# A change to a kernel

A Trainium2 kernel in raw Bass. Each change is traced through the code before it is run; then its result is given, and at the end why.

## The inputs

From the reference program:

~~~python
kernel_name = 'mk_decoder_postln_d2_seqx_r4_71c440'
~~~

The reference program's inputs, by name, type and shape:

~~~text
x: float32 [8, 256, 256]
ctx_768: float32 [8, 77, 192]
L0_attn_W_delta: float32 [256, 256]
L0_attn_b_delta: float32 [256]
L0_attn_W_value: float32 [256, 256]
L0_attn_b_value: float32 [256]
L0_xattn_Wq: float32 [256, 256]
L0_xattn_bq: float32 [256]
L0_xattn_Wk: float32 [256, 192]
L0_xattn_bk: float32 [256]
L0_xattn_Wv: float32 [256, 192]
L0_xattn_bv: float32 [256]
L0_ffn_Wg: float32 [256, 8]
L0_ffn_W_in: float32 [8, 256, 1024]
L0_ffn_W_out: float32 [8, 512, 256]
L1_attn_q_weight: float32 [256, 16, 16]
L1_attn_v_weight: float32 [256, 16, 16]
L1_attn_out_w: float32 [256, 256]
L1_attn_out_b: float32 [256]
L1_xattn_Wq: float32 [256, 256]
L1_xattn_bq: float32 [256]
L1_xattn_Wk: float32 [192, 256]
L1_xattn_bk: float32 [256]
L1_xattn_Wv: float32 [192, 256]
L1_xattn_bv: float32 [256]
L1_ffn_expert_weights: float32 [64, 256, 256]
L1_ffn_hyperplanes: float32 [256, 6]
~~~

## The kernel

This version passes the check below. Parts that the changes do not touch are left out, as marked.

~~~python
from contextlib import ExitStack
import numpy as np
import concourse.bass as bass
import concourse.mybir as mybir
F32 = mybir.dt.float32
BF16 = mybir.dt.bfloat16
I32 = mybir.dt.int32
ALU = mybir.AluOpType
ACT = mybir.ActivationFunctionType
AX = mybir.AxisListType
P = 128
B = 8
T = 256
D = 256
DC = D // P
S = B * T
NT = S // P
TK = 77
CD = 192
CK = CD // 2
E0 = 8
F0 = 512
CAP = 640
ET = CAP // P
NST = E0 * ET
HALF = CAP // 2
NH = 16
HD = 16
NB6 = 6
EPS = 1e-5
BIG = 8192.0
_CF = {}
_n = 0
for _name, _w in (("ident", P), ("bmask", P), ("iota", P), ("w8", NT * E0), ("smask", 2 * NT * E0),
                  ("acon", 2 * NT), ("pcol", 1), ("sel0", P), ("ones", P), ("w6", 2 * NB6), ("p6", 2 * NB6),
                  ("negh", 2)):
    _CF[_name] = (_n, _n + _w)
    _n += _w
CFW = _n
def shape_constants():
    c = np.zeros((P, CFW), np.float32)
    def put(name, v):
        a, b = _CF[name]
        c[:, a:b] = v
    put("ident", np.eye(P))
    put("bmask", np.kron(np.eye(P // HD), np.ones((HD, HD))) * HD ** -0.5)
    put("iota", np.arange(P)[None, :])
    put("w8", np.tile(E0 - np.arange(E0), NT)[None, :])
# ... lines 49 to 57 left out
    put("w6", np.tile(NB6 - np.arange(NB6), 2)[None, :])
    put("p6", np.tile(2.0 ** np.arange(NB6), 2)[None, :])
    put("negh", -0.5)
    return c
def program(nc, A, out, Y, X2):
    ctx = ExitStack()
    with ctx:
        def sb(name, shape, dt=F32):
            return ctx.enter_context(nc.sbuf_tensor("sb_" + name, shape, dt))
        def sem(name):
            return ctx.enter_context(nc.semaphore(name))
        cf = sb("cf", [P, CFW])
        C = {k: cf[:, a:b] for k, (a, b) in _CF.items()}
        ident = C["ident"]
        ltri = sb("ltri", [P, P], BF16)
        onesb = sb("onesb", [P, P], BF16)
        xt = sb("xt", [P, NT, D])
        wdv = sb("wdv", [P, 2 * DC * D])
        wd, wv = (wdv[:, i * DC * D:(i + 1) * DC * D].rearrange("p (c n) -> p c n", c=DC) for i in range(2))
# ... lines 77 to 79 left out
        G = [a[:].rearrange("p (c n) -> p c n", c=DC) for a in Ga]
# ... lines 81 to 88 left out
        hyp = sb("hyp", [P, DC, NB6])
        big = sb("big", [P, 21504])
        def view(a, c, n=None, parts=P):
            return big[0:parts, a:a + c * n].rearrange("p (c n) -> p c n", c=c)
        kf = view(10240, DC, B * TK)
        wk = [view(11520 + l * 512, 2, D, CK + 1) for l in range(2)]
# ... lines 95 to 100 left out
        cx = view(16384, 2, B * TK, CK + 1)
        zero = big[:, 20480:21504]
        xf = big[:, 0:4096].rearrange("p (c t) -> p c t", c=DC)
        WI, WO = 2048, 1024
        win = [big[:, 4096 + i * 3072:4096 + i * 3072 + 2048].rearrange("p (c f) -> p c f", c=DC) for i in range(2)]
        wou = [big[:, 4096 + i * 3072 + 2048:4096 + (i + 1) * 3072].rearrange("p (c f) -> p c f", c=F0 // P) for i in range(2)]
        inpT = [big[:, 10240 + i * 1280:10240 + (i + 1) * 1280].rearrange("p (j n) -> p j n", j=ET) for i in range(2)]
        inpF = [big[:, 12800 + i * 1280:12800 + (i + 1) * 1280].rearrange("p (c n) -> p c n", c=DC) for i in range(2)]
        hid = big[:, 15360:15360 + 2560].rearrange("p (c n) -> p c n", c=F0 // P)
        ge = [big[:, 17920 + i * 320:17920 + (i + 1) * 320] for i in range(2)]
        oe = [big[:, 18560 + i * 256:18560 + (i + 1) * 256] for i in range(4)]
        rA = big[:, 0:4096]
        qa = big[:, 0:2048].rearrange("p (t n) -> p t n", t=B)
        ua = big[:, 2048:4096].rearrange("p (t n) -> p t n", t=B)
        ua2 = big[:, 4096:6144].rearrange("p (t n) -> p t n", t=B)
        qa2 = big[:, 6144:8192].rearrange("p (t n) -> p t n", t=B)
        dif = big[:, 8192:8192 + 7168]
        att = [big[:, 15360 + i * 1024:15360 + (i + 1) * 1024] for i in range(2)]
        prod = [big[:, 17408 + i * 2048:17408 + (i + 1) * 2048].rearrange("p (s n) -> p s n", s=B) for i in range(2)]
        ph = sb("ph", [P, 4 * DC * T])
        th, a1, dv1, hs = (ph[:, i * DC * T:(i + 1) * DC * T].rearrange("p (c n) -> p c n", c=DC) for i in range(4))
        y1 = [sb(f"y1{i}", [P, DC, T]) for i in range(2)]
        xs = [sb(f"xs{i}", [P, 2, D]) for i in range(2)]
        xsf = [sb(f"xsf{i}", [P, DC, T]) for i in range(2)]
        x2f = [sb(f"x2f{i}", [P, DC, T]) for i in range(2)]
        vb = [sb(f"vb{i}", [P, DC, T]) for i in range(1)][0]
        pr = [sb(f"pr{i}", [P, 2, TK]) for i in range(2)]
        pt = [sb(f"pt{i}", [TK, T]) for i in range(2)]
        y2 = [sb(f"y2{i}", [P, 2, D]) for i in range(2)]
# ... lines 130 to 137 left out
        bk = [ctx.enter_context(nc.psum_tensor(f"bank{i}", [P, 512], F32)) for i in range(8)]
        sems = {}
        def q(name):
            if name not in sems:
                sems[name] = sem(name)
            return sems[name]
        NSETUP = 27
        def tiles_of(m):
            g, i = m // 4, m % 4
            return [2 * (2 * i) + g, 2 * (2 * i + 1) + g]
# ... lines 148 to 161 left out
        rt = sb("rt", [P, 12, 2 * NB6])
        rz = sb("rz", [P, B, NH])
        zz = sb("zz", [P, B, NH])
        bh = sb("bh", [P, 2, DC])
        y6b, y3 = x2f, y1
        xbs = sb("xbs", [P, 2, D])
        dsq = sb("dsq", [P, 28, NH])
        rMb_t = sb("rMb", [P, 2 * NT * E0], BF16)
        rMb = rMb_t[:]
        ohl = ph[:].bitcast(BF16).rearrange("p (n c) -> p n c", n=2 * NT)
        ohh = big[:, 18560:20480].bitcast(BF16).rearrange("p (n c) -> p n c", n=2 * NT)
        sb_small = sb("small", [P, 12, 2 * NT])
        sb_tab = big[:, 3328:3568]
        block = ctx.enter_context(nc.Block())
        @block.sync
        def _(sp):
            xr = A["xT"].rearrange("(c p) t -> p c t", p=P)
            sp.dma_start(xf[:, :, 0:T], xr[:, :, 0:T]).then_inc(q("in_x0"), 16)
            sp.dma_start(wv, A["Wv"].rearrange("(c p) e -> p c e", p=P)).then_inc(q("in_a"), 16)
            sp.dma_start(bdv[:], A["bdv"]).then_inc(q("in_a"), 16)
            sp.dma_start(xf[:, :, T:2 * T], xr[:, :, T:2 * T]).then_inc(q("in_x1"), 16)
            sp.dma_start(xf[:, :, 2 * T:], xr[:, :, 2 * T:]).then_inc(q("in_x2"), 16)
            for l in range(2):
                sp.dma_start(wvx[l][0:CK, :, :], A[f"Wvx{l}"].rearrange("(c p) e -> p c e", p=CK)).then_inc(q("in_k"), 16)
                sp.dma_start(wvx[l][CK:CK + 1, 1, :], A[f"bvx{l}"]).then_inc(q("in_k"), 16)
                sp.dma_start(wq[l], A[f"Wq{l}"].rearrange("(c p) e -> p c e", p=P)).then_inc(q("in_k"), 16)
                sp.dma_start(bq[l][:], A[f"bq{l}"]).then_inc(q("in_k"), 16)
            sp.dma_start(wg[:], A["Wg"].rearrange("(c p) e -> p c e", p=P)).then_inc(q("in_k"), 16)
            for n, w in (("qw", qw), ("qwT", qwT), ("vw", vw), ("woT", woT)):
                sp.dma_start(w[:, :, :], A[n].rearrange("(c p) e -> p c e", p=P)).then_inc(q("in_w"), 16)
            sp.dma_start(obr[:], A["obr"]).then_inc(q("in_w"), 16)
            sp.dma_start(hyp[:], A["hyp"].rearrange("(p j) k -> p j k", j=DC)).then_inc(q("in_w"), 16)
            sp.wait_ge(q("zero"), 1)
            yz = Y.rearrange("(p r) n -> p (r n)", p=P)
            for i in range(8):
                sp.dma_start(yz[:, i * 1024:(i + 1) * 1024], zero).then_inc(q("yz"), 16)
            def load_expert(e):
                if e >= 2:
                    sp.wait_ge(q("mm2"), ET * (e - 1))
                sp.dma_start(win[e % 2], A["W_in"][e].rearrange("(c p) f -> p c f", p=P)).then_inc(q(f"in_e{e % 2}"), 16)
                sp.dma_start(wou[e % 2], A["W_out"][e].rearrange("(c p) f -> p c f", p=P)).then_inc(q(f"in_e{e % 2}"), 16)
            load_expert(0)
            load_expert(1)
            for b in range(B):
                sp.wait_ge(q("n2"), b + 1)
                sp.dma_start(X2[b * T:(b + 1) * T, :].rearrange("(h p) n -> p h n", p=P), xt[:, 2 * b:2 * b + 2, :]).then_inc(q("x2d"), 16)
            for e in range(2, E0):
                load_expert(e)
            for m in range(8):
                if m == 0:
                    for r in range(4):
                        sp.wait_ge(q(f"sc{r}"), 16 * NST // 4)
                    sp.wait_ge(q("yz"), 128)
                if m >= 2:
                    sp.wait_ge(q("y3"), m - 1)
                for h, n in enumerate(tiles_of(m)):
                    src = Y.rearrange("(k n p) d -> n p k d", k=2, p=P)[n]
                    sp.dma_start(yb[m % 2][:, h, :, :], src).then_inc(q(f"yl{m % 2}"), 16)
            for m in range(8):
                sp.wait_ge(q("n6"), m + 1)
                for h, n in enumerate(tiles_of(m)):
                    sp.dma_start(out[n // 2, (n % 2) * P:(n % 2 + 1) * P, :], y6[m % 2][:, h, :]).then_inc(q(f"od{m % 2}"), 16)
            for r in range(2):
                sp.wait_ge(q(f"od{r}"), 128)
        @block.gpsimd
        def _(pool):
            pool.memset(zero, 0.0).then_inc(q("zero"), 1)
            def power(k, m):
                pool.wait_ge(q(f"ve{k}"), m + 1)
                pool.tensor_tensor(rs[k][:, m % 2, :], ve[k][:, m % 2, :], C["negh"], ALU.pow).then_inc(q(f"rs{k}"), 1)
            pool.wait_ge(q("in_c"), 48)
            for s in range(B + 2):
                if 1 <= s <= B:
                    power(0, s - 1)
                if s < B:
                    pool.wait_ge(q("th"), s + 1)
                    if s >= 1:
                        pool.wait_ge(q("scan"), s)
                    pool.tensor_scalar(a1, th, -0.5, 0.5, ALU.mult, ALU.add).then_inc(q("a1"), 1)
                if s >= 2:
                    power(1, s - 2)
            pool.wait_ge(q("bdE"), 1)
            for c in range(DC):
                i = pool.tensor_tensor(bd[:, c, :], bd[:, c, :], C["bmask"], ALU.mult)
            i.then_inc(q("bd"), 1)
            def gather(e):
                if e == 0:
                    pool.wait_ge(q("idx"), 1)
                    pool.wait_ge(q("bqP"), 4)
                    pool.wait_ge(q("x2d"), 16 * B)
                if e >= 2:
                    pool.wait_ge(q("ttr"), ET * (e - 1))
                for j in range(ET):
                    pool.indirect_dma_start(out=inpT[e % 2][:, j, :], out_offset=None, in_=X2[:, :],
                                            in_offset=bass.IndirectOffsetOnAxis(ap=idx[:, 0, e * ET + j:e * ET + j + 1], axis=0)
                                            ).then_inc(q(f"ga{e % 2}{j}"), 16)
            def scatter(e):
                for j in range(ET):
                    n = e * ET + j
                    if n == 0:
                        pool.wait_ge(q("yz"), 128)
                    pool.wait_ge(q("oe"), n + 1)
                    pool.indirect_dma_start(out=Y[:, :], out_offset=bass.IndirectOffsetOnAxis(ap=idx[:, 1, n:n + 1], axis=0),
                                            in_=oe[n % 4], in_offset=None, bounds_check=2 * S - 1, oob_is_err=False
                                            ).then_inc(q(f"sc{n % 4}"), 16)
            gather(0)
            for e in range(E0):
                if e + 1 < E0:
                    gather(e + 1)
                scatter(e)
            def chunk_weights(m):
                for h in range(2):
                    n = 2 * m + h
                    pool.wait_ge(q("widx"), m + 1)
                    if n >= 2:
                        pool.wait_ge(q("ws"), n - 1)
                    for k in range(2):
                        pool.indirect_dma_start(out=we[n % 2][:, k, :], out_offset=None, in_=A["EW"],
                                                in_offset=bass.IndirectOffsetOnAxis(ap=widx[m % 2][:, 2 * h + k:2 * h + k + 1], axis=0)
                                                ).then_inc(q(f"we{n % 2}"), 16)
            def subtract(m):
                g, i = m // 4, m % 4
                t = 2 * i
                if t == 0:
                    return
                pool.wait_ge(q("que"), 2 * m + 1)
                if m >= 1:
                    pool.wait_ge(q("ds"), m)
                Q = (qa, qa2)[g]
                pool.tensor_tensor(dif[:, 0:t * D].rearrange("p (s n) -> p s n", s=t), Q[:, t:t + 1, :].to_broadcast([P, t, D]), Q[:, 0:t, :],
                                   ALU.subtract).then_inc(q("difP"), 1)
            def add_bias(s):
                if s >= 1:
                    pool.wait_ge(q("y4"), s)
                pool.wait_ge(q("n3"), s + 1)
                for h, n in enumerate(tiles_of(s)):
                    i = pool.tensor_tensor(xbs[:, h, :], xt[:, n, :], obr[:], ALU.add)
                i.then_inc(q("xb"), 1)
            def sum_weights(b):
                for h in range(2):
                    n = 2 * b + h
                    pool.wait_ge(q(f"we{n % 2}"), 32 * (b + 1))
                    if n >= 2:
                        pool.wait_ge(q("fm"), n - 1)
                    pool.tensor_tensor(ws[n % 2], we[n % 2][:, 0, :], we[n % 2][:, 1, :], ALU.add).then_inc(q("ws"), 1)
            for f in range(5):
                if f < 5:
                    power(2, f)
                if f >= 1:
                    subtract(f - 1)
            for s in range(8 + 5):
                if s < 8:
                    add_bias(s)
                if 4 <= s <= 11:
                    sum_weights(s - 4)
                if 2 <= s <= 9:
                    power(4, s - 2)
                if 3 <= s <= 10:
                    chunk_weights(s - 3)
                if s < 8:
                    power(3, s)
                if 4 <= s <= 11:
                    power(5, s - 4)
                if s < 4:
                    subtract(s + 4)
                if s < 3:
                    power(2, s + 5)
        @block.scalar
        def _(act):
            act.dma_start(wd, A["Wd"].rearrange("(c p) e -> p c e", p=P)).then_inc(q("in_d"), 16)
            act.dma_start(cf[:], A["cf"]).then_inc(q("in_c"), 16)
            act.dma_start(ltri[:], A["ltri"]).then_inc(q("in_c"), 16)
            act.dma_start(onesb[:], A["onesb"]).then_inc(q("in_c"), 16)
            act.dma_start(cx[0:CK, :, :], A["ctxT"].rearrange("(c p) t -> p c t", p=CK)).then_inc(q("in_cx"), 16)
            act.dma_start(cx[CK:CK + 1, 1, :], A["ones1"]).then_inc(q("in_cx"), 16)
            for l in range(2):
                act.dma_start(wk[l][0:CK, :, :], A[f"Wk{l}"].rearrange("(c p) e -> p c e", p=CK)).then_inc(q("in_cx"), 16)
                act.dma_start(wk[l][CK:CK + 1, 1, :], A[f"bk{l}"]).then_inc(q("in_cx"), 16)
            def keys(l, k0, g0):
# ... lines 341 to 356 left out
                for b in range(B):
                    n = l * B + b
                    act.wait_ge(q("vP"), n + 1)
                    act.activation(vx[l][:, b, :], bk[g0 + n % 2][0:TK, 0:D], ACT.Copy).then_inc(q("vE"), 1)
            def norm(k, m, src, dst, done, waits=()):
                act.wait_ge(q(f"nb{k}"), m + 1)
                for w, n in waits:
                    if n > 0:
                        act.wait_ge(q(w), n)
                for h in range(2):
                    i = act.activation(dst(h), src(h), ACT.Identity, bias=nb[k][:, m % 2, h:h + 1], scale=rs[k][:, m % 2, h:h + 1])
                i.then_inc(q(done), 1)
            def evac(dst, src, ready, n, done, waits=()):
                act.wait_ge(q(ready), n)
                for w, v in waits:
                    if v > 0:
                        act.wait_ge(q(w), v)
                act.activation(dst, src, ACT.Copy).then_inc(q(done), 1)
            def softmax_exp(b, ready, done, free):
                act.wait_ge(q(ready), b + 1)
                if b >= 2:
                    act.wait_ge(q(free), b - 1)
                for h in range(2):
                    i = act.activation(pr[b % 2][:, h, :], bk[5][:, h * TK:(h + 1) * TK], ACT.Exp, bias=nm[:, b % 2, h:h + 1],
                                       accum_out=sm[:, b % 2, h:h + 1])
                i.then_inc(q(done), 1)
            for s in range(B + 3):
                if s >= 3:
                    b = s - 3
                    norm(1, b, lambda h: y2[b % 2][:, h, :], lambda h: xt[:, 2 * b + h, :], "n2")
                if 1 <= s <= B:
                    b = s - 1
                    norm(0, b, lambda h: bk[2][:, h * D:(h + 1) * D], lambda h: xs[b % 2][:, h, :], "n1", [("y2", b - 1), ("x1T", b - 1)])
                if s < B:
                    act.wait_ge(q("z"), s + 1)
# ... lines 392 to 424 left out
            def inp_evac(e):
                for j in range(ET):
                    n = e * ET + j
                    act.wait_ge(q("ttr"), n + 1)
                    if e >= 2:
                        act.wait_ge(q("mm1"), 8 * (e - 1))
                    act.activation(inpF[e % 2][:, :, j * P:(j + 1) * P], bk[6 + n % 2][:, 0:D].rearrange("p (c t) -> p c t", c=DC),
                                   ACT.Copy).then_inc(q("ife"), 1)
            inp_evac(0)
            for e in range(E0):
                for u in range(8):
                    n = 8 * e + u
                    act.wait_ge(q("mm1"), n + 1)
                    if n >= 2:
                        act.wait_ge(q("hid"), n - 1)
                    act.activation(ge[n % 2], bk[n % 2][:, 0:HALF], ACT.Gelu).then_inc(q("ge"), 1)
                if e + 1 < E0:
                    inp_evac(e + 1)
            def front(m):
                norm(2, m, lambda h: y3[m % 2][:, h, :], lambda h: xt[:, tiles_of(m)[h], :], "n3")
                evac(xsf[m % 2][:].rearrange("p c t -> p (c t)"), bk[4][:], "x3T", m + 1, "x3f", [("qu", 2 * m - 2)])
                g = m // 4
                for h in range(2):
                    n = 2 * m + h
                    act.wait_ge(q("qu"), n + 1)
                    t = 2 * (m % 4) + h
                    act.activation((qa, qa2)[g][:, t, :], bk[h][:, 0:D], ACT.Copy)
                    act.activation((ua, ua2)[g][:, t, :], bk[h][:, D:2 * D], ACT.Copy).then_inc(q("que"), 1)
            def distances(m):
                g, i = m // 4, m % 4
                at3 = att[g].rearrange("p (t s h) -> p t s h", t=B, s=B)
                for h in range(2):
                    t = 2 * i + h
                    if t == 0:
                        continue
                    if h == 0:
                        act.wait_ge(q("difP"), 3 * g + i)
                    else:
                        act.wait_ge(q("dif"), m + 1)
                    o = (0, 6 * D)[h]
                    act.activation(dif[:, o:o + t * D], dif[:, o:o + t * D], ACT.Square).then_inc(q("sq"), 1)
                act.wait_ge(q("ds"), m + 1)
                for h in range(2):
                    t = 2 * i + h
                    if t:
                        a = t * (t - 1) // 2
                        act.activation(at3[:, t, 0:t, :], dsq[:, a:a + t, :], ACT.Exp, scale=-HD ** -0.5).then_inc(q("e1"), 1)
            def front_steps(f):
                if f < 8:
                    front(f)
                if f >= 1:
                    distances(f - 1)
            for f in range(4):
                front_steps(f)
            distances(3)
            for s in range(8 + 6):
                if 1 <= s <= 8:
                    b = s - 1
                    norm(3, b, lambda h: y4[b % 2][:, h, :], lambda h: xs[b % 2][:, h, :], "n4", [("y5", b - 1), ("x4T", b - 1)])
                if 3 <= s <= 10:
                    b = s - 3
                    norm(4, b, lambda h: y2[b % 2][:, h, :], lambda h: x5s[b % 2][:, h, :], "n5", [("y6", b - 1), ("x5T", b - 1)])
                if 5 <= s <= 12:
                    b = s - 5
                    norm(5, b, lambda h: y6b[b % 2][:, h, :], lambda h: y6[b % 2][:, h, :], "n6", [(f"od{b % 2}", 32 * (b // 2))])
                if 1 <= s <= 8:
                    b = s - 1
# ... lines 492 to 495 left out
                if s < 8:
                    n = 2 * s
                    evac(aof[0].rearrange("p c t -> p (c t)"), bk[2][:, 0:256], "ao", n + 1, "aof", [("op", n - 1)])
                if 1 <= s <= 8:
                    softmax_exp(s - 1, "mx2", "ex2", "pT2")
                if 2 <= s <= 9:
                    b = s - 2
                    evac(pt[b % 2][:], bk[6][0:TK, 0:T], "pT2", b + 1, "pte2", [("pv2", b - 1)])
                if s < 8:
                    n = 2 * s + 1
                    evac(aof[1].rearrange("p c t -> p (c t)"), bk[3][:, 0:256], "ao", n + 1, "aof", [("op", n - 1)])
                if s < 4:
                    front(s + 4)
                    distances(s + 4)
        @block.tensor
        def _(pe):
            def tr4(dst, src, ready, n, done, waits=(), strided=False):
                pe.wait_ge(q(ready), n)
                for w, v in waits:
                    if v > 0:
                        pe.wait_ge(q(w), v)
                for a in range(2):
                    for c in range(2):
                        blk = src[:, a, c::2] if strided else src[:, a, c * P:(c + 1) * P]
                        i = pe.transpose(dst[:, c * 256 + a * P:c * 256 + (a + 1) * P], blk, ident)
                i.then_inc(q(done), 1)
            def keys(l, k0, g0, part):
# ... lines 523 to 564 left out
            def scores(l, b, xfm, ready, free, done, seqs):
                pe.wait_ge(q(ready), b + 1)
                if b >= 1:
                    pe.wait_ge(q(free), b)
                for h in range(2):
                    cs = slice(seqs[h] * TK, (seqs[h] + 1) * TK)
                    for k in range(DC):
                        pe.matmul(bk[5][:, h * TK:(h + 1) * TK], xfm[:, k, h * P:(h + 1) * P], G[l][:, k, cs], start=k == 0, stop=False)
                    i = pe.matmul(bk[5][:, h * TK:(h + 1) * TK], C["sel0"], bqk[l][:, cs], start=False, stop=True)
                i.then_inc(q(done), 1)
            def probs_tr(b, ready, free, done):
                pe.wait_ge(q(ready), b + 1)
                if b >= 1:
                    pe.wait_ge(q(free), b)
                for h in range(2):
                    i = pe.transpose(bk[6][0:TK, h * P:(h + 1) * P], pr[b % 2][:, h, :], ident)
                i.then_inc(q(done), 1)
            def values(l, b, ready, free, done, seqs):
                pe.wait_ge(q(ready), b + 1)
                if b >= 1:
                    pe.wait_ge(q(free), b)
                for h in range(2):
                    i = pe.matmul(bk[7][:, h * D:(h + 1) * D], pt[b % 2][:, h * P:(h + 1) * P], vx[l][:, seqs[h], :], start=True, stop=True)
                i.then_inc(q(done), 1)
            for s in range(B + 3):
                if 1 <= s <= B:
# ... lines 591 to 596 left out
                    for h in range(2):
                        for c in range(DC):
                            i = pe.transpose(bk[2][:, h * D + c * P:h * D + (c + 1) * P], y1[b % 2][:, c, h * P:(h + 1) * P], ident)
                    i.then_inc(q("yT"), 1)
                if s < B:
# ... lines 602 to 625 left out
                if s >= 3:
                    b = s - 3
                    tr4(bk[4], xt[:, 2 * b:2 * b + 2, :], "n2", b + 1, "x2T", [("x2f", b)])
                if 2 <= s <= B + 1:
                    values(0, s - 2, "pte", "y2", "pv", (s - 2, s - 2))
# ... lines 631 to 666 left out
            def inp_tr(e):
                for j in range(ET):
                    n = e * ET + j
                    pe.wait_ge(q(f"ga{e % 2}{j}"), 16 * (e // 2 + 1))
                    if n >= 2:
                        pe.wait_ge(q("ife"), n - 1)
                    for c in range(DC):
                        i = pe.transpose(bk[6 + n % 2][:, c * P:(c + 1) * P], inpT[e % 2][:, j, c * P:(c + 1) * P], ident)
                    i.then_inc(q("ttr"), 1)
            inp_tr(0)
            pe.wait_ge(q("idx"), 1)
            for e in range(E0):
# ... lines 679 to 694 left out
                for j in range(ET):
# ... lines 696 to 700 left out
                    i.then_inc(q("mm2"), 1)
            def front(m):
                a, b_ = tiles_of(m)
                tr4(bk[4], xt[:, a:b_ + 1:2, :], "n3", m + 1, "x3T", [("x3f", m), ("x4f", m - 4), ("x5f", m - 6)])
                pe.wait_ge(q("x3f"), m + 1)
                for h in range(2):
                    n = 2 * m + h
                    if n >= 2:
                        pe.wait_ge(q("que"), n - 1)
                    if m >= 4:
                        pe.wait_ge(q("y4"), m - 3)
                    if m >= 8:
                        pe.wait_ge(q("y6"), m - 7)
                    for k in range(DC):
                        i = pe.matmul(bk[h][:], xsf[m % 2][:, k, h * P:(h + 1) * P], quw[:, k, :], start=k == 0, stop=k == DC - 1)
                    i.then_inc(q("qu"), 1)
            def attend(s, h):
                n = 2 * s + h
                pe.wait_ge(q("prd"), n + 1)
                if n >= 2:
                    pe.wait_ge(q("aof"), n - 1)
                for c in range(DC):
                    for u in range(B):
                        i = pe.matmul(bk[2 + h][:, c * P:(c + 1) * P], prod[n % 2][:, u, c * P:(c + 1) * P], ident, start=u == 0, stop=u == B - 1)
                i.then_inc(q("ao"), 1)
            pe.wait_ge(q("oe"), NST)
            for m in range(4):
                front(m)
            for s in range(8 + 5):
                if 1 <= s <= 8:
                    b = s - 1
                    tr4(bk[4], xs[b % 2], "n4", b + 1, "x4T", [("x5f", b - 3), ("x3f", min(b + 5, 8))])
                if 3 <= s <= 10:
                    b = s - 3
                    tr4(bk[4], x5s[b % 2], "n5", b + 1, "x5T", [("x4f", min(b + 3, 8)), ("x3f", min(b + 7, 8))], strided=True)
                if s < 8:
# ... lines 737 to 777 left out
                if s < 4:
                    front(s + 4)
        @block.vector
        def _(v):
            def chain(i):
                link[0] += 1
                i.then_inc(q("own"), 1)
                v.wait_ge(q("own"), link[0])
# ... lines 786 to 788 left out
            def bias_rows():
                v.wait_ge(q("in_c"), 48)
                v.wait_ge(q("in_k"), 144)
                for l in range(2):
                    for k in range(DC):
                        i = v.tensor_scalar(bqb[l][:, k, :], C["ones"], bq[l][:, k:k + 1], None, ALU.mult)
                    i.then_inc(q("bqb"), 1)
            def stats(k, m, src, ready=None):
                p = m % 2
                if ready:
                    v.wait_ge(q(ready), m + 1)
                for h in range(2):
                    i = v.bn_stats(st[k][:, p, h, :], src(h))
                chain(i)
                for h in range(2):
                    i = v.bn_aggr(mv[k][:, p, h, :], st[k][:, p, h, :])
                chain(i)
                if m >= 2:
                    v.wait_ge(q(f"rs{k}"), m - 1)
                v.tensor_scalar(ve[k][:, p, :], mv[k][:, p, :, 1], EPS, None, ALU.add).then_inc(q(f"ve{k}"), 1)
            def nbias(k, m, waits=()):
                p = m % 2
                v.wait_ge(q(f"rs{k}"), m + 1)
                for w, n in waits:
                    if n > 0:
                        v.wait_ge(q(w), n)
                v.scalar_tensor_tensor(out=nb[k][:, p, :], in0=mv[k][:, p, :, 0], scalar=-1.0, in1=rs[k][:, p, :],
                                       op0=ALU.mult, op1=ALU.mult).then_inc(q(f"nb{k}"), 1)
            def row_max(b, ready, done):
                v.wait_ge(q(ready), b + 1)
                v.tensor_reduce(nm[:, b % 2, :], bk[5][:, 0:2 * TK].rearrange("p (h n) -> p h n", h=2), AX.X, ALU.max, negate=True).then_inc(q(done), 1)
            def attended(b, pv, y, free, k):
                v.wait_ge(q(pv), b + 1)
                if b >= 2:
                    v.wait_ge(q(free), b - 1)
                chain(v.reciprocal(rc[:, b % 2, :], sm[:, b % 2, :]))
                for h in range(2):
                    i = v.scalar_tensor_tensor(out=y2[b % 2][:, h, :], in0=bk[7][:, h * D:(h + 1) * D], scalar=rc[:, b % 2, h:h + 1],
                                               in1=xs[b % 2][:, h, :], op0=ALU.mult, op1=ALU.add)
                i.then_inc(q(y), 1)
                v.wait_ge(q(y), b + 1)
                stats(k, b, lambda h: y2[b % 2][:, h, :])
# ... lines 831 to 858 left out
            def R(a):
                return rA[:, a * 128:(a + 1) * 128].rearrange("p (n e) -> p n e", e=E0)
            sc_ = sb_small
            k2 = NT * 2
            def over(x, w=E0):
                return x.unsqueeze(2).to_broadcast([P, x.shape[1], w])
# ... lines 865 to 868 left out
            v.wait_ge(q("r2"), 1)
            chain(v.tensor_reduce(sc_[:, 1, 0:NT], R(1), AX.X, ALU.add))
            chain(v.reciprocal(sc_[:, 2, 0:NT], sc_[:, 1, 0:NT]))
            chain(v.tensor_tensor(R(2), R(1), over(sc_[:, 2, 0:NT]), ALU.mult))
            w8 = C["w8"].rearrange("p (n e) -> p n e", e=E0)
            M = rA[:, 1024:1280].rearrange("p (n e) -> p n e", e=E0)
            top = sc_[:, 3, 0:k2]
            c8 = sc_[:, 4, 0:k2]
            for k in range(2):
                a, b_ = k * NT, (k + 1) * NT
                chain(v.tensor_reduce(top[:, a:b_], R(2), AX.X, ALU.max))
                chain(v.tensor_tensor(R(3), R(2), over(top[:, a:b_]), ALU.is_equal))
                chain(v.tensor_tensor(R(4), R(3), w8, ALU.mult))
                chain(v.tensor_reduce(c8[:, a:b_], R(4), AX.X, ALU.max))
                chain(v.tensor_tensor(M[:, a:b_, :], w8, over(c8[:, a:b_]), ALU.is_equal))
                if k == 0:
# ... lines 885 to 895 left out
            loc, hi, lo, keep = (sc_[:, i, 0:k2] for i in (5, 6, 7, 8))
            chain(v.tensor_reduce(loc, loc8, AX.X, ALU.add))
            chain(v.tensor_scalar(hi, loc, float(P), None, ALU.is_ge))
            for j in range(2, ET):
# ... lines 900 to 905 left out
            ohf = rA[:, 2048:2048 + 1280].rearrange("p (n c) -> p n c", n=k2)
            chain(v.tensor_tensor(ohf, C["iota"][:, 0:NST].unsqueeze(1).to_broadcast([P, k2, NST]), over(hi, NST), ALU.is_equal))
            v.tensor_tensor(ohl, C["iota"].unsqueeze(1).to_broadcast([P, k2, P]), over(lo, P), ALU.is_equal)
            v.tensor_copy(ohh[:, :, 2 * NST:3 * NST], ohf)
            v.tensor_scalar(ohh[:, :, NST:2 * NST], ohf, C["pcol"], None, ALU.mult)
# ... lines 911 to 928 left out
            for e in range(E0):
# ... lines 930 to 936 left out
                for j in range(ET):
# ... lines 938 to 941 left out
                    v.tensor_copy(oe[n % 4], bk[4 + n % 2][:, 0:D]).then_inc(q("oe"), 1)
            def returned(m):
                v.wait_ge(q(f"yl{m % 2}"), 32 * (m // 2 + 1))
                if m >= 2:
                    v.wait_ge(q("n3"), m - 1)
                for h, n in enumerate(tiles_of(m)):
                    i = v.scalar_tensor_tensor(out=y3[m % 2][:, h, :], in0=yb[m % 2][:, h, 0, :], scalar=gate[:, 0, n:n + 1], in1=xt[:, n, :],
                                               op0=ALU.mult, op1=ALU.add)
                chain(i)
                for h, n in enumerate(tiles_of(m)):
                    i = v.scalar_tensor_tensor(out=y3[m % 2][:, h, :], in0=yb[m % 2][:, h, 1, :], scalar=gate[:, 1, n:n + 1], in1=y3[m % 2][:, h, :],
                                               op0=ALU.mult, op1=ALU.add)
                i.then_inc(q("y3"), 1)
                v.wait_ge(q("y3"), m + 1)
                stats(2, m, lambda h: y3[m % 2][:, h, :])
            def distances(m):
                g, i_ = m // 4, m % 4
                Q = (qa, qa2)[g]
                t = 2 * i_ + 1
                v.wait_ge(q("que"), 2 * m + 2)
                if m >= 1:
                    v.wait_ge(q("ds"), m)
                v.tensor_tensor(dif[:, 6 * D:(6 + t) * D].rearrange("p (s n) -> p s n", s=t), Q[:, t:t + 1, :].to_broadcast([P, t, D]), Q[:, 0:t, :],
                                ALU.subtract).then_inc(q("dif"), 1)
            def reduce_distances(m):
                g, i_ = m // 4, m % 4
                v.wait_ge(q("sq"), 7 * g + 2 * i_ + 1)
                if g == 1 and i_ == 0:
                    v.wait_ge(q("e1"), 7)
                for t in (2 * i_, 2 * i_ + 1):
                    if t:
                        a = t * (t - 1) // 2
                        o = 0 if t % 2 == 0 else 6 * D
                        i = v.tensor_reduce(dsq[:, a:a + t, :], dif[:, o:o + t * D].rearrange("p (s h d) -> p s h d", h=NH, d=HD), AX.X, ALU.add)
                i.then_inc(q("ds"), 1)
            def weights(g):
                a = att[g]
                at3 = a.rearrange("p (t s h) -> p t s h", t=B, s=B)
                v.wait_ge(q("e1"), 7 * g + 7)
                for t in range(B):
                    i = v.memset(at3[:, t, t, :], 1.0)
                    if t:
                        i = v.tensor_copy(at3[:, 0:t, t, :], at3[:, t, 0:t, :])
                chain(i)
                chain(v.tensor_reduce(zz[:], a.rearrange("p (t s h) -> p t h s", t=B, s=B), AX.X, ALU.add))
                chain(v.reciprocal(rz[:], zz[:]))
                chain(v.tensor_tensor(at3, at3, rz[:].unsqueeze(2).to_broadcast([P, B, B, NH]), ALU.mult))
            def weigh(s, h):
                g = s // 4
                n = 2 * s + h
                t = 2 * (s % 4) + h
                if n >= 2:
                    v.wait_ge(q("ao"), n - 1)
                w = att[g].rearrange("p (t s h) -> p t s h", t=B, s=B)[:, t, :, :]
                v.tensor_tensor(prod[n % 2].rearrange("p s (h d) -> p (s h) d", d=HD),
                                (ua, ua2)[g].rearrange("p s (h d) -> p (s h) d", d=HD),
                                w.rearrange("p s h -> p (s h)").unsqueeze(2).to_broadcast([P, B * NH, HD]), ALU.mult).then_inc(q("prd"), 1)
            def chunk_sums(b):
                v.wait_ge(q("x5f"), b + 1)
                chain(v.tensor_reduce(emb[:], x5f[b % 2][:].rearrange("p c (h t) -> p c h t", h=2), AX.X, ALU.add))
                if b >= 1:
                    v.wait_ge(q("pj"), b)
                for h in range(2):
                    i = v.tensor_tensor(eh[:, :, h, :], hyp[:], emb[:, :, h:h + 1].to_broadcast([P, DC, NB6]), ALU.mult)
                i.then_inc(q("eh"), 1)
            def choose(b):
                def V6(i):
                    return rt[:, i, :].rearrange("p (h n) -> p h n", h=2)
                v.wait_ge(q("pj"), b + 1)
                v.tensor_copy(rt[:, 0, :], bk[5][:, 256:256 + 2 * NB6]).then_inc(q("pjr"), 1)
                v.wait_ge(q("pjr"), b + 1)
                e1, mn, fc, fl, bt, e2 = (rt[:, i, 0:2] for i in (3, 4, 5, 6, 7, 8))
                v.scalar_tensor_tensor(out=rt[:, 1, :], in0=rt[:, 0, :], scalar=0.0, in1=C["p6"], op0=ALU.is_gt, op1=ALU.mult)
                chain(v.scalar_tensor_tensor(out=rt[:, 2, :], in0=rt[:, 0, :], scalar=-1.0, in1=rt[:, 0, :], op0=ALU.mult, op1=ALU.max))
                v.tensor_reduce(e1, V6(1), AX.X, ALU.add)
                chain(v.tensor_reduce(mn, V6(2), AX.X, ALU.min))
                chain(v.tensor_tensor(V6(9), V6(2), over(mn, NB6), ALU.is_equal))
                chain(v.tensor_tensor(rt[:, 9, :], rt[:, 9, :], C["w6"], ALU.mult))
                chain(v.tensor_reduce(fc, V6(9), AX.X, ALU.max))
                chain(v.tensor_tensor(V6(9), C["w6"].rearrange("p (h n) -> p h n", h=2), over(fc, NB6), ALU.is_equal))
                v.tensor_tensor(rt[:, 10, :], rt[:, 9, :], C["p6"], ALU.mult)
                chain(v.tensor_tensor(rt[:, 11, :], rt[:, 9, :], rt[:, 1, :], ALU.mult))
                v.tensor_reduce(fl, V6(10), AX.X, ALU.add)
                chain(v.tensor_reduce(bt, V6(11), AX.X, ALU.add))
                chain(v.tensor_tensor(e2, e1, fl, ALU.add))
                chain(v.scalar_tensor_tensor(out=e2, in0=bt, scalar=-2.0, in1=e2, op0=ALU.mult, op1=ALU.add))
                if b >= 2:
                    v.wait_ge(q("we0"), 32 * (b - 1))
                    v.wait_ge(q("we1"), 32 * (b - 1))
                wi = widx[b % 2][:].rearrange("p (h k) -> p h k", k=2)
                v.tensor_scalar(wi[:, :, 0], e1, float(P), C["pcol"], ALU.mult, ALU.add)
                v.tensor_scalar(wi[:, :, 1], e2, float(P), C["pcol"], ALU.mult, ALU.add).then_inc(q("widx"), 1)
            returned(0)
            for f in range(4):
                nbias(2, f, [("n3", f - 1)])
                returned(f + 1)
                if f >= 1:
                    reduce_distances(f - 1)
                distances(f)
            reduce_distances(3)
            weights(0)
            for s in range(8 + 6):
                if 1 <= s <= 8:
                    nbias(3, s - 1, [("n4", s - 2)])
                if 3 <= s <= 10:
                    nbias(4, s - 3, [("n5", s - 4)])
                if 5 <= s <= 12:
                    nbias(5, s - 5, [("n6", s - 6)])
                if s < 4:
                    nbias(2, s + 4, [("n3", s + 3)])
                if s < 8:
                    weigh(s, 0)
                    weigh(s, 1)
                if 1 <= s <= 8:
                    row_max(s - 1, "scQ", "mx2")
                if 3 <= s <= 10:
                    chunk_sums(s - 3)
                if 2 <= s <= 9:
                    attended(s - 2, "pv2", "y5", "n5", 4)
                if 3 <= s <= 10:
                    choose(s - 3)
                if s < 8:
                    v.wait_ge(q("op"), 2 * s + 2)
                    v.wait_ge(q("xb"), s + 1)
                    if s >= 2:
                        v.wait_ge(q("n4"), s - 1)
                    v.tensor_tensor(y4[s % 2][:], bk[0][:].rearrange("p (h n) -> p h n", h=2), xbs[:], ALU.add).then_inc(q("y4"), 1)
                    v.wait_ge(q("y4"), s + 1)
                    stats(3, s, lambda h: y4[s % 2][:, h, :])
                if 4 <= s <= 11:
                    b = s - 4
                    v.wait_ge(q("fm"), 2 * b + 2)
                    if b >= 2:
                        v.wait_ge(q("n6"), b - 1)
                    v.scalar_tensor_tensor(out=y6b[b % 2][:].rearrange("p h n -> p (h n)"), in0=bk[1][:], scalar=0.5,
                                           in1=x5s[b % 2][:].rearrange("p h n -> p (h n)"), op0=ALU.mult, op1=ALU.add).then_inc(q("y6"), 1)
                    v.wait_ge(q("y6"), b + 1)
                    stats(5, b, lambda h: y6b[b % 2][:, h, :])
                if s < 4:
                    distances(s + 4)
                    reduce_distances(s + 4)
                    if s < 3:
                        returned(s + 5)
                    if s == 3:
                        weights(1)
def kernel(x, ctx_768, L0_attn_W_delta, L0_attn_b_delta, L0_attn_W_value, L0_attn_b_value, L0_xattn_Wq, L0_xattn_bq, L0_xattn_Wk,
           L0_xattn_bk, L0_xattn_Wv, L0_xattn_bv, L0_ffn_Wg, L0_ffn_W_in, L0_ffn_W_out, L1_attn_q_weight, L1_attn_v_weight, L1_attn_out_w,
           L1_attn_out_b, L1_xattn_Wq, L1_xattn_bq, L1_xattn_Wk, L1_xattn_bk, L1_xattn_Wv, L1_xattn_bv, L1_ffn_expert_weights,
           L1_ffn_hyperplanes):
    import concourse.bacc as bacc
    from concourse.bass_utils import run_bass_kernel_spmd
    import ml_dtypes
    c = np.ascontiguousarray
    n = np.asarray
    arrays = {
        "xT": c(n(x).reshape(S, D).T), "ctxT": c(n(ctx_768).reshape(B * TK, CD).T),
        "Wd": c(n(L0_attn_W_delta).T), "Wv": c(n(L0_attn_W_value).T),
        "bdv": c(np.stack([n(L0_attn_b_delta), n(L0_attn_b_value)]).reshape(2, DC, P).transpose(2, 0, 1)),
        "Wq0": c(n(L0_xattn_Wq)), "bq0": c(n(L0_xattn_bq).reshape(DC, P).T), "Wk0": c(n(L0_xattn_Wk).T), "bk0": c(n(L0_xattn_bk)[None]),
        "Wvx0": c(n(L0_xattn_Wv).T), "bvx0": c(n(L0_xattn_bv)[None]),
        "Wq1": c(n(L1_xattn_Wq).T), "bq1": c(n(L1_xattn_bq).reshape(DC, P).T), "Wk1": c(n(L1_xattn_Wk)), "bk1": c(n(L1_xattn_bk)[None]),
        "Wvx1": c(n(L1_xattn_Wv)), "bvx1": c(n(L1_xattn_bv)[None]),
        "Wg": c(n(L0_ffn_Wg)), "W_in": c(n(L0_ffn_W_in)), "W_out": c(n(L0_ffn_W_out)),
        "qw": c(n(L1_attn_q_weight).reshape(D, D)), "qwT": c(n(L1_attn_q_weight).reshape(D, D).T),
        "vw": c(n(L1_attn_v_weight).reshape(D, D)), "woT": c(n(L1_attn_out_w).T),
        "obr": c(np.broadcast_to(n(L1_attn_out_b), (P, D))), "hyp": c(n(L1_ffn_hyperplanes)),
        "EW": c(n(L1_ffn_expert_weights).reshape(64 * P, 2 * D)),
        "cf": shape_constants(), "ones1": np.ones((1, B * TK), np.float32),
        "ltri": np.triu(np.ones((P, P), np.float32), 1).astype(ml_dtypes.bfloat16),
        "onesb": np.ones((P, P), ml_dtypes.bfloat16),
    }
    nc = bacc.Bacc("TRN2", target_bir_lowering=False, num_devices=1)
    A = {k: nc.dram_tensor(k, a.shape, mybir.dt.from_np(a.dtype), kind="ExternalInput").ap() for k, a in arrays.items()}
    out = nc.dram_tensor("out", (B, T, D), F32, kind="ExternalOutput").ap()
    Y = nc.dram_tensor("expert_rows", (2 * S, D), F32, kind="Internal").ap()
    X2 = nc.dram_tensor("x2_rows", (S, D), F32, kind="Internal").ap()
    program(nc, A, out, Y, X2)
    r = run_bass_kernel_spmd(nc, [arrays], core_ids=[0])
    return r.results[0]["out"]
~~~

## The check

Each version is built for the chip and then run in the instruction-level simulator with its race detector on. The run must end, and the outputs must be finite and agree with the reference within bounds. A version can fail by a data race, a semaphore race, a deadlock, NaN or inf, wrong values, a read of memory that it has not written, or a refusal by the build. The simulator fills memory that was never written with NaN and refuses most reads of bytes that still belong to an earlier tile.

## Change 1, to the kernel above

~~~diff
--- before.py
+++ after.py
@@ -114,7 +114,7 @@
         ua = big[:, 2048:4096].rearrange("p (t n) -> p t n", t=B)
         ua2 = big[:, 4096:6144].rearrange("p (t n) -> p t n", t=B)
         qa2 = big[:, 6144:8192].rearrange("p (t n) -> p t n", t=B)
-        dif = big[:, 8192:8192 + 7168]
+        dif = [big[:, 8192 + i * 13 * D:8192 + (i + 1) * 13 * D] for i in range(2)]
         att = [big[:, 15360 + i * 1024:15360 + (i + 1) * 1024] for i in range(2)]
         prod = [big[:, 17408 + i * 2048:17408 + (i + 1) * 2048].rearrange("p (s n) -> p s n", s=B) for i in range(2)]
         ph = sb("ph", [P, 4 * DC * T])
@@ -285,10 +285,10 @@
                 if t == 0:
                     return
                 pool.wait_ge(q("que"), 2 * m + 1)
-                if m >= 1:
-                    pool.wait_ge(q("ds"), m)
+                if m >= 2:
+                    pool.wait_ge(q("ds"), m - 1)
                 Q = (qa, qa2)[g]
-                pool.tensor_tensor(dif[:, 0:t * D].rearrange("p (s n) -> p s n", s=t), Q[:, t:t + 1, :].to_broadcast([P, t, D]), Q[:, 0:t, :],
+                pool.tensor_tensor(dif[m % 2][:, 0:t * D].rearrange("p (s n) -> p s n", s=t), Q[:, t:t + 1, :].to_broadcast([P, t, D]), Q[:, 0:t, :],
                                    ALU.subtract).then_inc(q("difP"), 1)
             def add_bias(s):
                 if s >= 1:
@@ -316,12 +316,12 @@
                     sum_weights(s - 4)
                 if 2 <= s <= 9:
                     power(4, s - 2)
-                if 3 <= s <= 10:
-                    chunk_weights(s - 3)
                 if s < 8:
                     power(3, s)
                 if 4 <= s <= 11:
                     power(5, s - 4)
+                if 3 <= s <= 10:
+                    chunk_weights(s - 3)
                 if s < 4:
                     subtract(s + 4)
                 if s < 3:
@@ -441,8 +441,8 @@
                 if e + 1 < E0:
                     inp_evac(e + 1)
             def front(m):
-                norm(2, m, lambda h: y3[m % 2][:, h, :], lambda h: xt[:, tiles_of(m)[h], :], "n3")
                 evac(xsf[m % 2][:].rearrange("p c t -> p (c t)"), bk[4][:], "x3T", m + 1, "x3f", [("qu", 2 * m - 2)])
+            def front_out(m):
                 g = m // 4
                 for h in range(2):
                     n = 2 * m + h
@@ -462,20 +462,21 @@
                     else:
                         act.wait_ge(q("dif"), m + 1)
                     o = (0, 6 * D)[h]
-                    act.activation(dif[:, o:o + t * D], dif[:, o:o + t * D], ACT.Square).then_inc(q("sq"), 1)
+                    act.activation(dif[m % 2][:, o:o + t * D], dif[m % 2][:, o:o + t * D], ACT.Square).then_inc(q("sq"), 1)
                 act.wait_ge(q("ds"), m + 1)
                 for h in range(2):
                     t = 2 * i + h
                     if t:
                         a = t * (t - 1) // 2
                         act.activation(at3[:, t, 0:t, :], dsq[:, a:a + t, :], ACT.Exp, scale=-HD ** -0.5).then_inc(q("e1"), 1)
-            def front_steps(f):
-                if f < 8:
-                    front(f)
+            norm(2, 0, lambda h: y3[0][:, h, :], lambda h: xt[:, tiles_of(0)[h], :], "n3")
+            for f in range(4):
+                front(f)
+                if f < 3:
+                    norm(2, f + 1, lambda h: y3[(f + 1) % 2][:, h, :], lambda h: xt[:, tiles_of(f + 1)[h], :], "n3")
+                front_out(f)
                 if f >= 1:
                     distances(f - 1)
-            for f in range(4):
-                front_steps(f)
             distances(3)
             for s in range(8 + 6):
                 if 1 <= s <= 8:
@@ -505,7 +506,9 @@
                     n = 2 * s + 1
                     evac(aof[1].rearrange("p c t -> p (c t)"), bk[3][:, 0:256], "ao", n + 1, "aof", [("op", n - 1)])
                 if s < 4:
+                    norm(2, s + 4, lambda h: y3[s % 2][:, h, :], lambda h: xt[:, tiles_of(s + 4)[h], :], "n3")
                     front(s + 4)
+                    front_out(s + 4)
                     distances(s + 4)
         @block.tensor
         def _(pe):
@@ -720,8 +723,8 @@
                 if n >= 2:
                     pe.wait_ge(q("aof"), n - 1)
                 for c in range(DC):
-                    for u in range(B):
-                        i = pe.matmul(bk[2 + h][:, c * P:(c + 1) * P], prod[n % 2][:, u, c * P:(c + 1) * P], ident, start=u == 0, stop=u == B - 1)
+                    for u in range(B // 2):
+                        i = pe.matmul(bk[2 + h][:, c * P:(c + 1) * P], prod[n % 2][:, u, c * P:(c + 1) * P], ident, start=u == 0, stop=u == B // 2 - 1)
                 i.then_inc(q("ao"), 1)
             pe.wait_ge(q("oe"), NST)
             for m in range(4):
@@ -959,9 +962,9 @@
                 Q = (qa, qa2)[g]
                 t = 2 * i_ + 1
                 v.wait_ge(q("que"), 2 * m + 2)
-                if m >= 1:
-                    v.wait_ge(q("ds"), m)
-                v.tensor_tensor(dif[:, 6 * D:(6 + t) * D].rearrange("p (s n) -> p s n", s=t), Q[:, t:t + 1, :].to_broadcast([P, t, D]), Q[:, 0:t, :],
+                if m >= 2:
+                    v.wait_ge(q("ds"), m - 1)
+                v.tensor_tensor(dif[m % 2][:, 6 * D:(6 + t) * D].rearrange("p (s n) -> p s n", s=t), Q[:, t:t + 1, :].to_broadcast([P, t, D]), Q[:, 0:t, :],
                                 ALU.subtract).then_inc(q("dif"), 1)
             def reduce_distances(m):
                 g, i_ = m // 4, m % 4
@@ -972,7 +975,7 @@
                     if t:
                         a = t * (t - 1) // 2
                         o = 0 if t % 2 == 0 else 6 * D
-                        i = v.tensor_reduce(dsq[:, a:a + t, :], dif[:, o:o + t * D].rearrange("p (s h d) -> p s h d", h=NH, d=HD), AX.X, ALU.add)
+                        i = v.tensor_reduce(dsq[:, a:a + t, :], dif[m % 2][:, o:o + t * D].rearrange("p (s h d) -> p s h d", h=NH, d=HD), AX.X, ALU.add)
                 i.then_inc(q("ds"), 1)
             def weights(g):
                 a = att[g]
@@ -995,7 +998,9 @@
                 w = att[g].rearrange("p (t s h) -> p t s h", t=B, s=B)[:, t, :, :]
                 v.tensor_tensor(prod[n % 2].rearrange("p s (h d) -> p (s h) d", d=HD),
                                 (ua, ua2)[g].rearrange("p s (h d) -> p (s h) d", d=HD),
-                                w.rearrange("p s h -> p (s h)").unsqueeze(2).to_broadcast([P, B * NH, HD]), ALU.mult).then_inc(q("prd"), 1)
+                                w.rearrange("p s h -> p (s h)").unsqueeze(2).to_broadcast([P, B * NH, HD]), ALU.mult).then_inc(q("prw"), 1)
+                v.wait_ge(q("prw"), n + 1)
+                v.tensor_tensor(prod[n % 2][:, 0:B // 2, :], prod[n % 2][:, 0:B // 2, :], prod[n % 2][:, B // 2:B, :], ALU.add).then_inc(q("prd"), 1)
             def chunk_sums(b):
                 v.wait_ge(q("x5f"), b + 1)
                 chain(v.tensor_reduce(emb[:], x5f[b % 2][:].rearrange("p c (h t) -> p c h t", h=2), AX.X, ALU.add))
@@ -1032,14 +1037,18 @@
                 v.tensor_scalar(wi[:, :, 0], e1, float(P), C["pcol"], ALU.mult, ALU.add)
                 v.tensor_scalar(wi[:, :, 1], e2, float(P), C["pcol"], ALU.mult, ALU.add).then_inc(q("widx"), 1)
             returned(0)
-            for f in range(4):
-                nbias(2, f, [("n3", f - 1)])
-                returned(f + 1)
-                if f >= 1:
-                    reduce_distances(f - 1)
-                distances(f)
-            reduce_distances(3)
+            returned(1)
+            for f in range(6):
+                if f < 4:
+                    nbias(2, f, [("n3", f - 1)])
+                if 1 <= f <= 4:
+                    distances(f - 1)
+                if f + 2 <= 4:
+                    returned(f + 2)
+                if f >= 2:
+                    reduce_distances(f - 2)
             weights(0)
+            weigh(0, 0)
             for s in range(8 + 6):
                 if 1 <= s <= 8:
                     nbias(3, s - 1, [("n4", s - 2)])
@@ -1050,16 +1059,13 @@
                 if s < 4:
                     nbias(2, s + 4, [("n3", s + 3)])
                 if s < 8:
-                    weigh(s, 0)
                     weigh(s, 1)
+                if 3 <= s <= 10:
+                    chunk_sums(s - 3)
                 if 1 <= s <= 8:
                     row_max(s - 1, "scQ", "mx2")
-                if 3 <= s <= 10:
-                    chunk_sums(s - 3)
                 if 2 <= s <= 9:
                     attended(s - 2, "pv2", "y5", "n5", 4)
-                if 3 <= s <= 10:
-                    choose(s - 3)
                 if s < 8:
                     v.wait_ge(q("op"), 2 * s + 2)
                     v.wait_ge(q("xb"), s + 1)
@@ -1077,6 +1083,8 @@
                                            in1=x5s[b % 2][:].rearrange("p h n -> p (h n)"), op0=ALU.mult, op1=ALU.add).then_inc(q("y6"), 1)
                     v.wait_ge(q("y6"), b + 1)
                     stats(5, b, lambda h: y6b[b % 2][:, h, :])
+                if 3 <= s <= 10:
+                    choose(s - 3)
                 if s < 4:
                     distances(s + 4)
                     reduce_distances(s + 4)
@@ -1084,6 +1092,8 @@
                         returned(s + 5)
                     if s == 3:
                         weights(1)
+                if s < 7:
+                    weigh(s + 1, 0)
 def kernel(x, ctx_768, L0_attn_W_delta, L0_attn_b_delta, L0_attn_W_value, L0_attn_b_value, L0_xattn_Wq, L0_xattn_bq, L0_xattn_Wk,
            L0_xattn_bk, L0_xattn_Wv, L0_xattn_bv, L0_ffn_Wg, L0_ffn_W_in, L0_ffn_W_out, L1_attn_q_weight, L1_attn_v_weight, L1_attn_out_w,
            L1_attn_out_b, L1_xattn_Wq, L1_xattn_bq, L1_xattn_Wk, L1_xattn_bk, L1_xattn_Wv, L1_xattn_bv, L1_ffn_expert_weights,
~~~

### Trace

1. Hunks in order.
- `dif` becomes two slots of 13·D = 3328 columns of `big`.
- Pool `subtract` uses `dif[m % 2]` and waits `ds` at m-1.
- Pool moves `chunk_weights` behind `power(3)` and `power(5)`.
- Scalar splits `front` into `front` and `front_out`; `norm(2, f + 1)` goes between them.
- Scalar `Square` uses `dif[m % 2]`.
- Tensor `attend` sums 4 blocks instead of 8.
- Vector `distances` and `reduce_distances` use the slots.
- `weigh` gets semaphore `prw` and a folding add on `prod`.
- The Vector prologue is rescheduled; `weigh(s+1, 0)` moves to the end of a step.
- `chunk_sums` goes before `row_max` (bank 5), and `choose` goes after the y4 and y6 blocks.

2. Bytes of `dif`. Slot 0 is columns 8192 to 11520, slot 1 is 11520 to 14848. Even t is at most 6 and fills 0 to 6·D; odd t is at most 7 and fills 6·D to 13·D. Everything fits exactly, and stays inside the old range ending at 15360, below `att`. Earlier tenants of that range are expert buffers. `que` follows Tensor's `pe.wait_ge(q("oe"), NST)`, and the subtracts wait on `que`, so those tenants are retired.

3. Is a `dif` slot reused too soon? `subtract(3)` writes slot 1 after `ds` >= 2, which means `reduce_distances(1)` finished reading slot 1. `distances(2)` waits `ds` >= 1, so slot 0 has been read. `distances(7)` waits 6. m = 0 and 1 touch fresh slots. The in-place squares precede the reduction through `sq` thresholds 1, 3, 5, 7, then 8 and so on; Scalar squares in that order. The distance is right.

4. Prologue liveness. Vector: `returned(0)`, `returned(1)`, `nbias(2,0)`, `returned(2)`, which needs `n3` >= 1 from the hoisted `norm(2,0)`; that needs only `nb2` = 1.
- f=1: `nbias(2,1)`, `distances(0)` needs `que` 2. Scalar runs `front(0)`, `norm(2,1)` (nb2 = 2, available), `front_out(0)`. Then `returned(3)` needs `n3` 2.
- f=2: `nbias(2,2)` needs `rs2` 3; Pool does `power(2,2)` before `subtract(1)`, and `ve2` 3 came from `returned(2)`. `distances(1)` needs `que` 4 and `returned(4)` needs `n3` 3; Scalar reaches `norm(2,2)` and `front_out(1)` before its `distances(0)`. Then `reduce_distances(0)` gets `sq` 1 and releases Scalar's `ds` 1.
- f=3: `nbias(2,3)` releases `norm(2,3)`; `distances(2)` gets `que` 6; `reduce_distances(1)` needs `sq` 3, with `difP` 1 from `subtract(1)`.
- f=4: `distances(3)` needs `que` 8, `reduce_distances(2)` follows.
- f=5: `reduce_distances(3)`.
No circle shows.

5. Statistics slots with `returned` running two ahead. `returned(2)` rewrites `y3[0]` after `n3` >= 1, and `mv[2]` slot 0 behind the same wait, which covers the read in `nbias(2,0)` through `nb2`. Scalar's `norm` also reads `rs[2]`: can `power(2,2)` overwrite `rs` slot 0 under it? Pool waits `ve2` >= 3, posted after `returned(2)` passed `n3` >= 1, so `norm(2,0)` is done. `nb` slot 0 is rewritten by `nbias(2,2)` behind `n3` 1. The hoisted norm writes `xt` tiles 4 and 6 after Tensor's transposes of 0 and 2 (`front(0)` waits `x3T`), and the tiles are disjoint.

6. The fold in `weigh`. The product posts `prw`, `v.wait_ge(q("prw"), n + 1)` holds the add, and the add posts `prd`. The Vector page says the pipeline drain does not make a same-engine read-after-write safe, so that wait is needed, and it is there. The add covers blocks 0..3 plus 4..7, in place at identical addresses, with both inputs on the same partitions. Tensor then sums u = 0..3 with stop at 3, so all eight contributions remain. The call order is n = 0, 1, 2, ..., 15: `weigh(0,0)`, step 0 gives 1 then 2, step 1 gives 3 then 4, step 7 gives 15 with nothing after. The count matches. Slot reuse waits `ao` >= n-1, the completion of n-2.

7. Does early `weigh(4,0)` see group 1? It comes after `weights(1)` at s == 3, whose chain ends the `att[1]` writes, and `distances(7)` has waited `que` 16, so `ua2` is complete. `weigh(0,0)` follows `weights(0)`, with `que` 8 already passed.

8. Bank 5. `row_max` reads columns 0 to 153, and the projection that `choose` reads occupies 256 to 267 of the same bank. Formerly `eh` was posted after `row_max(s-1)`, so it also ordered the projection's writes behind that read. Now `eh` can come first. Does the projection collide with `row_max`? The PSUM page makes a TensorE write and a VectorE read in one bank and quadrant an error even on disjoint columns. The projection's waits are in left-out lines 737 to 777. Printed evidence: Scalar's `softmax_exp(s-1)` reads the same bank after `mx2`, and `eh` never covered that read. The passing version therefore had to order the projection against that exp by something else, and the exp is behind `row_max` by `act.wait_ge(q(ready), b + 1)`. Such an order covers `row_max` too. This is an inference, not a printed wait.

9. `choose(s-3)` now waits behind `op` 2s+2 and `fm` 2(s-4)+2. `fm` for s-4 needs `ws`, hence `chunk_weights(s-4)`, hence `choose(s-4)` of the previous step. At s=4, `choose(0)` was in step 3. Pool in step s now runs `power(3,s)` and `power(5,s-4)` before waiting `widx` s-2. Vector issues `ve3`, `ve5`, then `widx`, so both sides agree; the old Pool order would have hung. `chunk_weights` waits `ws` up to 2s-6, and `sum_weights(s-4)` has given exactly that. Last trip: at s=10 Pool does `power(5,6)` then `chunk_weights(7)`, and at s=11 `sum_weights(7)`. A later scores write must wait for `pjr`; scores for s needs y4(s) through n4, so it lies in the next step. The exact Tensor position is not printed.

10. `chunk_sums(s-3)` before `row_max` needs `x5f`. Its transpose needs `n5`, `x4f` and `x3f`; `nbias(4)` is issued before it on Vector, so `row_max` is not required. Scalar's evacuation of `x5f` is in left-out lines 492 to 495, before the exp as far as the printed order goes.

11. Main-loop Scalar steps 0 to 3 keep the old order: norm, evacuation, `front_out`, distances; `y3[s % 2]` equals `y3[(s + 4) % 2]`. `returned(s+5)` waits `n3` s+4, already posted.

12. Weighing. No fault is established. The riskiest new access is the projection's write into bank 5 beside `row_max`, closed indirectly by `softmax_exp`'s wait on `mx2` and the order the exp itself required. The folding add is closed by `v.wait_ge(q("prw"), n + 1)`. The remaining doubt lies in the unprinted Tensor lines; the forecast is a pass.

Verdict before the run: it passes the check (chance of passing: 84 in 100).

### Result

The version passed the check.

## Why change 1 passed

A near version deadlocked:

~~~text
DeadlockException: Deadlock detected!
simulate(): machine quiescent with 9 timeline(s) still parked — deadlock:
  Core 0: DVE waits for an instruction of its own.
  Core 0: DVE is stuck at I-4563 (TensorTensor, kernel.py:967): ds (Sem150) is 0 and must be >= 1. DVE I-4581 (TensorReduce, kernel.py:978) would add 1, but comes 12 instructions after this wait, on the same engine; 7 more instructions would add to it.
  Core 0: PL is stuck at I-532 (TensorTensor, kernel.py:291): ds (Sem150) is 0 and must be >= 1. DVE I-4581 (TensorReduce, kernel.py:978) would add 1, but comes 12 instructions after I-4563, where DVE is stuck; 7 more instructions would add to it.
[cut]
~~~

From that version to this one:

~~~diff
--- before.py
+++ after.py
@@ -115,5 +115,5 @@
         ua2 = big[:, 4096:6144].rearrange("p (t n) -> p t n", t=B)
         qa2 = big[:, 6144:8192].rearrange("p (t n) -> p t n", t=B)
-        dif = big[:, 8192:8192 + 7168]
+        dif = [big[:, 8192 + i * 13 * D:8192 + (i + 1) * 13 * D] for i in range(2)]
         att = [big[:, 15360 + i * 1024:15360 + (i + 1) * 1024] for i in range(2)]
         prod = [big[:, 17408 + i * 2048:17408 + (i + 1) * 2048].rearrange("p (s n) -> p s n", s=B) for i in range(2)]
@@ -286,8 +286,8 @@
                     return
                 pool.wait_ge(q("que"), 2 * m + 1)
-                if m >= 1:
-                    pool.wait_ge(q("ds"), m)
+                if m >= 2:
+                    pool.wait_ge(q("ds"), m - 1)
                 Q = (qa, qa2)[g]
-                pool.tensor_tensor(dif[:, 0:t * D].rearrange("p (s n) -> p s n", s=t), Q[:, t:t + 1, :].to_broadcast([P, t, D]), Q[:, 0:t, :],
+                pool.tensor_tensor(dif[m % 2][:, 0:t * D].rearrange("p (s n) -> p s n", s=t), Q[:, t:t + 1, :].to_broadcast([P, t, D]), Q[:, 0:t, :],
                                    ALU.subtract).then_inc(q("difP"), 1)
             def add_bias(s):
@@ -463,5 +463,5 @@
                         act.wait_ge(q("dif"), m + 1)
                     o = (0, 6 * D)[h]
-                    act.activation(dif[:, o:o + t * D], dif[:, o:o + t * D], ACT.Square).then_inc(q("sq"), 1)
+                    act.activation(dif[m % 2][:, o:o + t * D], dif[m % 2][:, o:o + t * D], ACT.Square).then_inc(q("sq"), 1)
                 act.wait_ge(q("ds"), m + 1)
                 for h in range(2):
@@ -963,7 +963,7 @@
                 t = 2 * i_ + 1
                 v.wait_ge(q("que"), 2 * m + 2)
-                if m >= 1:
-                    v.wait_ge(q("ds"), m)
-                v.tensor_tensor(dif[:, 6 * D:(6 + t) * D].rearrange("p (s n) -> p s n", s=t), Q[:, t:t + 1, :].to_broadcast([P, t, D]), Q[:, 0:t, :],
+                if m >= 2:
+                    v.wait_ge(q("ds"), m - 1)
+                v.tensor_tensor(dif[m % 2][:, 6 * D:(6 + t) * D].rearrange("p (s n) -> p s n", s=t), Q[:, t:t + 1, :].to_broadcast([P, t, D]), Q[:, 0:t, :],
                                 ALU.subtract).then_inc(q("dif"), 1)
             def reduce_distances(m):
@@ -976,5 +976,5 @@
                         a = t * (t - 1) // 2
                         o = 0 if t % 2 == 0 else 6 * D
-                        i = v.tensor_reduce(dsq[:, a:a + t, :], dif[:, o:o + t * D].rearrange("p (s h d) -> p s h d", h=NH, d=HD), AX.X, ALU.add)
+                        i = v.tensor_reduce(dsq[:, a:a + t, :], dif[m % 2][:, o:o + t * D].rearrange("p (s h d) -> p s h d", h=NH, d=HD), AX.X, ALU.add)
                 i.then_inc(q("ds"), 1)
             def weights(g):
~~~

The place most likely to break is the Vector prologue. `distances(f - 1)` now comes before `reduce_distances(f - 2)`, so at f=2 `distances(1)` precedes `reduce_distances(0)` on one queue, which starts instructions in program order. That is the deciding rule; the skill's PSUM page gives it as strict FIFO, and the message shows it.

In the near version `distances(1)` waits `ds` >= 1, and the first `ds` comes from `reduce_distances(0)`, later on that same engine. The message says so: DVE I-4563 needs `ds` at 1, and I-4581, the adder, comes 12 instructions after it. Pool I-532, likely `subtract(1)`, waits for the same value and is a consequence.

Here `if m >= 2:` with `v.wait_ge(q("ds"), m - 1)` lets m = 1 through. `distances(2)` at f=3 needs 1, given at f=2; `distances(3)` at f=4 needs 2, given at f=3. Pool carries the same relaxed wait.

The weaker wait is sound because `dif` now has two slots of 13·D columns. `subtract(3)` and `distances(3)` write slot 1 after `ds` >= 2, so `reduce_distances(1)` has read it. The earlier kernel called `reduce_distances(f - 1)` before `distances(f)`, which kept its stricter wait live.

The trace in hindsight. The forecast was right. Steps 3 and 4 decided it, one giving the `ds` thresholds, the other the prologue order. Step 4 lists `que`, `n3` and `sq` but never sets the `ds` wait of `distances` against that order, so the near version's trap stays unnamed.

Step 9 is false at "the old Pool order would have hung". In the printed lines `stats(3, s)` waits only `rs3` >= s-1, so Vector reaches `choose(s-3)` without `power(3, s)` or `power(5, s-4)`; the old order only delays them (not run).

Steps 8, 9 and 10 rest on left-out Tensor and Scalar lines. The pass settles that the checker finds no bank 5 conflict and no stall there; for the chip it settles nothing.

To carry over. When a producer is moved ahead of the reduction that frees its buffer on the same in-order engine, check that its reuse wait counts only reductions issued earlier on that queue, and that the buffer has as many slots as the new distance needs.
